# A change to a kernel

A Trainium2 kernel in raw Bass. Each change is traced through the code before it is run; then its result is given, and at the end why.

## The inputs

From the reference program:

~~~python
kernel_name = 'mk_vit_tower_d1_tok_img256_94b556'
~~~

The reference program's inputs, by name, type and shape:

~~~text
x: float32 [8, 3, 512, 512]
L0_tok_Wp: float32 [768, 256]
L0_tok_bp: float32 [256]
L0_tok_W1: float32 [2, 256]
L0_tok_b1: float32 [256]
L0_tok_W2: float32 [256, 256]
L0_tok_b2: float32 [256]
L0_attn_ln_gamma: float32 [256]
L0_attn_ln_beta: float32 [256]
L0_attn_W_qkv: float32 [768, 256]
L0_attn_W_gate: float32 [256, 256]
L0_attn_b_gate: float32 [256]
L0_attn_W_final: float32 [256, 256]
L0_attn_b_final: float32 [256]
L0_ffn_W1: float32 [256, 1024]
L0_ffn_b1: float32 [1024]
L0_ffn_Wg: float32 [1024, 8]
L0_ffn_bg: float32 [8]
L0_ffn_Wd: float32 [8, 1024, 256]
L0_ffn_bd: float32 [8, 256]
~~~

## The kernel

This version passes the check below. Parts that the changes do not touch are left out, as marked.

~~~python
from contextlib import ExitStack
import concourse.bass as bass
from concourse import mybir
F32 = mybir.dt.float32
F32R = mybir.dt.float32r
I32 = mybir.dt.int32
ALU = mybir.AluOpType
ACT = mybir.ActivationFunctionType
AX_X = mybir.AxisListType.X
P = 128
IMAGES = 8
TOKENS = 1024
TILES = TOKENS // P
ALL_TILES = IMAGES * TILES
D = 256
DC = D // P
KC = 3 * 16 * 16 // P
HALF = TOKENS // 2
HEADS, HD = 8, 32
GROUPS = HEADS // 4
STEPS = HEADS * TILES
HID = 1024
HC = HID // P
EXPERTS = 8
SLOTS = ALL_TILES + EXPERTS
# ... lines 26 to 30 left out
G_STEPS = STEPS // GROUPS
PR = 8
SR = 2
O_BANK, SPARE = 4, 6
EPS = 1e-5
SCALE = float(HD) ** -0.5
def vit_layer_kernel(nc, x, w_patch, pos_in, pos_w1, pos_w2, pos_bias, ln_gamma, ln_beta, w_qk, w_v,
# ... lines 38 to 42 left out
    with ExitStack() as ctx:
        def sem(name):
            return ctx.enter_context(nc.semaphore(name))
        def tensor(stack, name, shape, dt=F32):
            return stack.enter_context(nc.sbuf_tensor(name, shape, dt))
        ps = ctx.enter_context(nc.psum_tensor("ps", [P, 8, 512], F32))
        ident = tensor(ctx, "ident", [P, P])
        wf1 = tensor(ctx, "wf1", [P, 2, DC, HID], F32R)
        bf1 = tensor(ctx, "bf1", [P, HC])
        ones = tensor(ctx, "ones", [P, P], F32R)
        logits = tensor(ctx, "logits", [P, ALL_TILES, EXPERTS])
        up = tensor(ctx, "up", [P, P])
        rnk = tensor(ctx, "rnk", [P, EXPERTS])
        brt = tensor(ctx, "brt", [P, EXPERTS])
        sst = tensor(ctx, "sst", [P, SLOTS])
        tid = tensor(ctx, "tid", [P, ALL_TILES])
        col = tensor(ctx, "col", [P, P])
        sa = ExitStack()
        wp = tensor(sa, "wp", [P, KC, D])
        wqk = tensor(sa, "wqk", [P, DC, 2 * D])
        wv = tensor(sa, "wv", [P, DC, D])
        wg = tensor(sa, "wg", [P, DC, D])
        wfin = tensor(sa, "wfin", [P, DC, D])
        wr = tensor(sa, "wr", [P, HC, 32])
        posb = tensor(sa, "posb", [P, TILES, D])
        vecs = tensor(sa, "vecs", [P, 3, DC])
        gamma, beta, bgate = vecs[:, 0, :], vecs[:, 1, :], vecs[:, 2, :]
        hbgate = tensor(sa, "hbgate", [P, DC])
        bfin = tensor(sa, "bfin", [P, D])
        pick = tensor(sa, "pick", [P, EXPERTS])
        xt = tensor(sa, "xt", [P, 2, KC, P])
        hres = tensor(sa, "hres", [P, 2, TILES, D])
        a = tensor(sa, "a", [P, TILES, D])
# ... lines 76 to 90 stand in the diff
        gate = tensor(sa, "gate", [P, DC, TOKENS])
        staged = tensor(sa, "staged", [P, STAGED, HALF])
        turned = ExitStack()
        nt = tensor(turned, "nt", [P, DC, TOKENS])
        pr = tensor(turned, "pr", [P, PR, TOKENS])
        turned.close()
        rear = ExitStack()
        nt_high = tensor(rear, "nt_high", [P, DC, TOKENS], F32R)
        nt_low = tensor(rear, "nt_low", [P, DC, TOKENS], F32R)
        lt = tensor(rear, "lt", [P, 4, HALF])[:, 0, :]
        ht = tensor(rear, "ht", [P, HC, HALF])
        rear.close()
        posin = pr[0:3, 0, :]
        posw1 = pr[0:3, 1, 0:D]
        sa.close()
# ... lines 106 to 110 left out
        wd = tensor(sc, "wd", [P, 2, EXPERTS, HC, D], F32R)
        bd = tensor(sc, "bd", [P, EXPERTS, D], F32R)
        sb = ExitStack()
        wd_raw = tensor(sb, "wd_raw", [P, WD_BUFFERS, HC // 2, D])
# ... lines 115 to 129 left out
        place_f = tensor(sb, "place_f", [P, ALL_TILES])
        low_i = tensor(sb, "low_i", [P, ALL_TILES], I32)
        bd_raw = tensor(sb, "bd_raw", [EXPERTS, D])
        bd_parts = tensor(sb, "bd_parts", [EXPERTS, 2, D], F32R)
        sb.close()
        hg = tensor(sc, "hg", [P, 2, 2, HC, P], F32R)
# ... lines 136 to 145 stand in the diff
                     "row_in4 row_in5 gt_mm hg_high hg_low y_mm y_ready y_out0 y_out1 slots_in").split():
# ... lines 147 to 153 stand in the diff
        wd_in = [S[f"wd_in{i}"] for i in range(WD_BUFFERS)]
        def wd_piece(part, m):
# ... lines 156 to 164 stand in the diff
        def hold(eng, name, value):
            if not isinstance(value, int):
                value = eng.to_reg(value)
# ... lines 168 to 178 stand in the diff
                body(j)
        QK1_AT = {m: divmod(m, 2) for m in range(8)}
        EMBED_AT = {8 + m: divmod(m, 3) for m in range(24)}
        GATE_AT = {G_STEPS + 3 + m: divmod(m, 2) for m in range(4)}
        TURN_AT = {G_STEPS + 7 + j: j for j in range(8)}
        QK0_AT = {G_STEPS + 17 + 3 * j + c: (j, c) for j in range(4) for c in range(2)}
        LOW1_AT = {k + 2: j for k, (j, c) in QK1_AT.items() if c == 1}
        LOW0_AT = {k + 2: j for k, (j, c) in QK0_AT.items() if c == 1}
        NORM_AT = {2 + t: t for t in range(TILES)}
        SCALE_AT = {4 * i + 4: i for i in range(15) if i != 7}
        WEIGH_AT = {k: [(i, j) for i in range(15) if i != 7 for j in range(4)
                        if k == min(4 * i + 5 + j // 2 * 2, (i // TILES + 1) * G_STEPS - 1)] for k in range(STEPS)}
        assert max(EMBED_AT) < G_STEPS and max(LOW0_AT) < STEPS
# ... lines 192 to 205 stand in the diff
            def load_rest(b):
                for t in range(2, TILES):
                    hold(sp, "emb_mm", b * TILES + t - 1)
                    load_tile(b, t)
            def store_hidden(b, u):
                hf, kg, t = u // 8, u // 4 % 2, u % 4
                hold(sp, "hu_read", b * 16 + u + 1)
                sp.dma_start(rows_view[b, :, 4 * hf + t, kg * HALF:(kg + 1) * HALF], staged[:, u % STAGED, :]
                             ).then_inc(row_out[u % STAGED], 16)
            def load_stack(b, g, rear):
# ... lines 216 to 233 stand in the diff
                    for t in range(2):
                        hold(sp, "emb_mm", b * TILES + 7 + t)
                        load_tile(b + 1, t)
                    load_rest(b + 1)
                load_stack(b, 1, before)
                if before:
                    for u in range(4, 16):
                        store_hidden(b - 1, u)
            over_images(sp, image)
            for u in range(16):
                store_hidden(IMAGES - 1, u)
            sp.wait_ge(S["lg_done"], 2 * IMAGES)
            sp.wait_ge(S["h_out"], 16 * IMAGES)
            for i in range(STAGED):
                sp.wait_ge(row_out[i], 16 * IMAGES * 16 // STAGED)
            sp.dma_start(bd_raw[:], b_down).then_inc(S["bd_raw_in"], 16)
            def load_down(j):
                for i in range(WD_BUFFERS):
                    hold(sp, "wd_low", j * WD_BUFFERS + i + 1 - WD_BUFFERS)
                    sp.dma_start(wd_raw[:, i], w_down[j * WD_BUFFERS + i]).then_inc(wd_in[i], 16)
            over_pairs(sp, WD_PIECES // WD_BUFFERS, load_down)
            sp.wait_ge(S["bd_low"], 1)
            sp.wait_ge(S["bd_zero"], 1)
            for part in range(2):
                for e in range(EXPERTS):
                    sp.dma_start(bd[part:part + 1, e, :].bitcast(F32), bd_parts[e:e + 1, part, :].bitcast(F32)
                                 ).then_inc(S["bd_in"], 16)
            for i in range(2):
                sp.wait_ge(y_out[i], 16 * (SLOTS // 2))
        @block.gpsimd
# ... lines 264 to 281 stand in the diff
                                        ).then_inc(S["ha_ready"], 1)
# ... lines 283 to 298 stand in the diff
            nc.gpsimd.tensor_tensor(bd_parts[:, 1], bd_raw[:], bd_parts[:, 0].bitcast(F32), ALU.subtract
                                    ).then_inc(S["bd_low"], 1)
            def split_down(j):
                for i in range(WD_BUFFERS):
                    m = j * WD_BUFFERS + i
                    hold(pool, "wd_high", m + 1)
                    nc.gpsimd.tensor_tensor(wd_piece(1, m), wd_raw[:, i], wd_piece(0, m).bitcast(F32), ALU.subtract
# ... lines 306 to 308 left out
            pool.wait_ge(S["h_out"], 16 * IMAGES)
            pool.wait_ge(S["bd_in"], 16 * 2 * EXPERTS)
            for i in range(STAGED):
                pool.wait_ge(row_out[i], 16 * IMAGES * 16 // STAGED)
# ... lines 313 to 326 left out
                scatter_rows(s)
                if 1 <= s <= SLOTS - RING:
                    gather_rows(s + RING - 1)
        @block.tensor
        def _(pe):
# ... lines 332 to 353 stand in the diff
                    last = mm(spare(t)[:, 0:D], xt[:, t % 2, k, :], wp[:, k, :], start=(k == 0), stop=(k == KC - 1))
                if part == 2:
# ... lines 356 to 362 stand in the diff
                for t in range(4):
                    last = nc.tensor.transpose(spare(j)[:, t * P:(t + 1) * P],
                                               src[:, 4 * hf + t, c * P:(c + 1) * P], ident[:])
                last.then_inc(S["tr_mm"], 1)
            def project(b, g, j, c):
                hf, w = j // 2, j % 2
                if j >= 2 and c == 0:
                    wait(pe, "qk_lo", b * 8 + 4 * g + j - 1)
                last = mm(spare(j), wqk[:, c, w * D + g * P:w * D + (g + 1) * P],
                          nt[:, c, hf * HALF:(hf + 1) * HALF], start=(c == 0), stop=(c == DC - 1))
                if c == DC - 1:
# ... lines 374 to 381 stand in the diff
                    last = mm(ps[:, 2 * (k % SR) + j, :], stq[:, hh, i * P:(i + 1) * P],
                              stk[:, hh, j * 512:(j + 1) * 512], start=True, stop=True)
                last.then_inc(S["score_mm"], 1)
            def weigh(b, gi, j):
                i = gi % TILES
                if j == 0:
                    wait(pe, "vs_ready", b * 16 + gi + 1)
                    if i == 0:
                        wait(pe, "og_ready", b * 4 + 2 * (gi // TILES))
                for hh in range(4):
                    last = mm(ps[32 * hh:32 * hh + 32, O_BANK + j // 2, (j % 2) * D:(j % 2 + 1) * D], vs[:, gi % 2, hh, :],
                              pr[:, (4 * gi + hh) % PR, j * D:(j + 1) * D],
                              start=(i == 0 and j % 2 == 0), stop=(i == TILES - 1), skip_group_check=True)
                if j == 3:
                    last.then_inc(S["pv_mm"], 1)
            def values(b, pair):
                if pair == 0:
                    wait(pe, "qk_lo", b * 8 + 4)
                for j in (2 * pair, 2 * pair + 1):
                    if j >= 2:
                        wait(pe, "v_read", b * 4 + j - 1)
                    for t in range(2):
                        for c in range(DC):
                            last = mm(spare(j)[:, t * D:(t + 1) * D], nt[:, c, (2 * j + t) * P:(2 * j + t + 1) * P],
                                      wv[:, c, :], start=(c == 0), stop=(c == DC - 1), skip_group_check=True)
                    last.then_inc(S["v_mm"], 1)
            def gates(b, c2, hf, c):
                last = mm(spare(hf), wg[:, c, c2 * P:(c2 + 1) * P],
                          at[:, c, hf * HALF:(hf + 1) * HALF], start=(c == 0), stop=(c == DC - 1))
                if c == DC - 1:
                    last.then_inc(S["g_mm"], 1)
            def final(b):
                wait(pe, "og_ready", b * 4 + 4)
                for j in range(4):
                    if j >= 2:
                        wait(pe, "fin_h", b * 4 + j - 1)
                    elif isinstance(b, int) and b == IMAGES - 1:
                        wait(pe, "g_tanh", b * 4 + 3 + j)
                    else:
                        wait(pe, "v_read", b * 4 + 7 + j)
                    for t in range(2):
                        for c in range(DC):
                            last = mm(spare(j)[:, t * D:(t + 1) * D], gate[:, c, (2 * j + t) * P:(2 * j + t + 1) * P],
                                      wfin[:, c, :], start=(c == 0), stop=(c == DC - 1), skip_group_check=True)
                    last.then_inc(S["fin_mm"], 1)
            def norm_turn(b, exps):
                wait(pe, "xn_ready", b + 1)
                for j in range(4):
                    hf, c = j // 2, j % 2
                    if j % 2 == 0:
                        wait(pe, "exp_done", exps - 1 + j // 2)
                    for t in range(4):
                        last = nc.tensor.transpose(ps[:, j, t * P:(t + 1) * P],
                                                   n[:, 4 * hf + t, c * P:(c + 1) * P], ident[:])
                    last.then_inc(S["xt_mm"], 1)
            def hidden(b, hf, k, bank):
                half = slice(hf * HALF, (hf + 1) * HALF)
                for c in range(DC):
# ... lines 440 to 442 left out
                    last = mm(spare(bank), w_low, nt_high[:, c, half], start=False, stop=(c == DC - 1))
                last.then_inc(S["ff_mm"], 1)
            def partial_logits(b, hf, bank):
                wait(pe, "ff_act", b * 16 + 8 * hf + 8)
                for k in range(HC):
                    cg = 32 * (k % 4)
                    last = mm(spare(bank)[cg:cg + 32, :], wr[:, k, :], ht[:, k, :], start=(k < 4), stop=(k >= 4))
                last.then_inc(S["lg_mm"], 1)
            def turn_logits(b, hf, bank):
                wait(pe, "lt_ready", b * 2 + hf + 1)
                for t in range(4):
                    last = mm(spare(bank)[:, t * EXPERTS:(t + 1) * EXPERTS], lt[:, t * P:(t + 1) * P], pick[:],
                              start=True, stop=True)
                last.then_inc(S["lg2_mm"], 1)
            def turn_hidden(b, u):
# ... lines 458 to 461 left out
                for q in range(4):
                    last = nc.tensor.transpose(ps[:, u % 4, q * P:(q + 1) * P],
                                               ht[:, 4 * kg + q, t * P:(t + 1) * P], ident[:])
                last.then_inc(S["hu_mm"], 1)
            def router(b):
# ... lines 467 to 480 left out
                        wait(pe, "lg_done", b * 2 + 1)
                    else:
                        wait(pe, "ff_act", b * 16 + 8 + (k - 1 if k > 2 else 1))
                    hidden(b, 1, k, 1 if k == 1 else k)
                    turn_hidden(b, 4 + k)
# ... lines 486 to 503 stand in the diff
                    for j in range(4):
                        weigh(b - 1, 15, j)
                values(b, 1)
                if before:
                    final(b - 1)
                for j in range(2):
                    if before:
# ... lines 511 to 513 left out
                    for c in range(DC):
                        gates(b, 0, j, c)
                for k in range(STEPS):
                    if k == G_STEPS:
                        if after:
                            wait(pe, "emb_h", (b + 1) * TILES + TILES)
                        else:
                            wait(pe, "qk_lo", b * 8 + 8)
                        if before:
                            norm_turn(b - 1, b * STEPS + G_STEPS)
# ... lines 524 to 527 left out
                    if before and k in (G_STEPS, G_STEPS + 1):
                        wait(pe, "hu_read", b * 16 + 2 * (k - G_STEPS) - 2)
# ... lines 530 to 534 left out
                    if k in QK1_AT:
                        j, c = QK1_AT[k]
                        if j < 2 and c == 0:
                            wait(pe, "g_tanh", b * 4 + 1 + j)
                        project(b, 1, j, c)
                    if after and k in EMBED_AT:
                        t, part = EMBED_AT[k]
# ... lines 542 to 549 left out
                    if after and k in TURN_AT:
                        if TURN_AT[k] < 2:
                            wait(pe, "g_tanh", b * 4 + 3 + TURN_AT[k])
# ... lines 553 to 564 left out
            pe.wait_ge(S["fin_h"], IMAGES * 4)
# ... lines 566 to 570 left out
            pe.wait_ge(S["hu_read"], 16 * IMAGES)
            oh_flat = oh[:].rearrange("p t e -> p (t e)")
            mm(ps[:, 0, :], up[:], oh_flat, start=True, stop=True)
            mm(ps[:, 1, :], ones[:].bitcast(F32), oh_flat, start=True, stop=True).then_inc(S["r_mm"], 1)
            def sort(j, first, last):
                for i in range(2):
                    wait(pe, "val_ready", j * 2 + i + 1)
                    for t in range(8):
                        done = mm(ps[:, 2, 0:2 * SLOTS], row_hot[:, i, t, :], slot_val[:, i, t],
                                  start=(first and i == 0 and t == 0), stop=(last and i == 1 and t == 7),
                                  skip_group_check=True)
# ... lines 582 to 589 left out
            def turn_rows(s):
                for c in range(2):
# ... lines 592 to 594 left out
                    for q in range(4):
                        last = nc.tensor.transpose(ps[:, 2 * (s % 2) + c, q * P:(q + 1) * P],
                                                   rows[:, s % RING, (4 * c + q) * P:(4 * c + q + 1) * P], ident[:])
                    last.then_inc(S["gt_mm"], 1)
            def expert_rows(s):
                wait(pe, "y_ready", s - 1)
                e = pe.value_load(slot_expert[0:1, s:s + 1], min_val=0, max_val=EXPERTS - 1)
                o = ps[:, 4 + s % 2, 0:D]
                for k in range(HC):
                    if k % 4 == 0:
                        wait(pe, "hg_low", 2 * s + k // 4 + 1)
                    for h_part, w_part in ((0, 0), (0, 1), (1, 0)):
                        mm(o, hg[:, s % 2, h_part, k, :], wd[:, w_part, bass.ds(e, 1), k, :],
                           start=(k == 0 and h_part == w_part), stop=False)
                mm(o, ones[:], bd[:, bass.ds(e, 1), :], start=False, stop=True).then_inc(S["y_mm"], 1)
# ... lines 610 to 612 left out
                if s + 1 < SLOTS:
                    turn_rows(s + 1)
                expert_rows(s)
        @block.scalar
        def _(act):
# ... lines 618 to 632 stand in the diff
                if w < 2:
                    actv(nt[:, w, hf * HALF:(hf + 1) * HALF], spare(j), ACT.Identity,
                         bias=beta[:, w:w + 1], scale=gamma[:, w:w + 1]).then_inc(S["tr_read"], 1)
                else:
                    actv(at[:, w - 2, hf * HALF:(hf + 1) * HALF], spare(j), ACT.Identity).then_inc(S["tr_read"], 1)
            def high(b, g, j):
# ... lines 639 to 648 stand in the diff
                wait(act, "g_mm", b * 4 + 2 * c + hf + 1)
                actv(gate[:, c, hf * HALF:(hf + 1) * HALF], spare(hf), ACT.Tanh,
                     bias=hbgate[:, c:c + 1], scale=0.5).then_inc(S["g_tanh"], 1)
            def stage_hidden(b, u):
                wait(act, "hu_mm", b * 16 + u + 1)
                if u >= STAGED:
                    wait(act, row_out[u % STAGED], 16 * (b * (16 // STAGED) + u // STAGED))
                actv(staged[:, u % STAGED, :], ps[:, u % 4, :], ACT.Identity).then_inc(S["hu_read"], 1)
            def router(b):
                for j in range(4):
                    wait(act, "xt_mm", b * 4 + j + 1)
                    actv(nt_high[:, j % 2, (j // 2) * HALF:(j // 2 + 1) * HALF], ps[:, j, :], ACT.Identity).then_inc(S["xt_high"], 1)
                for hf in range(2):
                    for k in range(HC):
# ... lines 663 to 667 left out
                        actv(ht[:, k, :], spare(bank), ACT.Gelu, bias=bf1[:, k:k + 1]).then_inc(S["ff_act"], 1)
                        if hf == 1 or k >= 4:
                            stage_hidden(b, 8 * hf + k - 4)
                for u in range(12, 16):
                    stage_hidden(b, u)
            for j in range(8):
# ... lines 674 to 679 stand in the diff
                    wait(act, "vs_ready", b * 16)
                    actv(v[:, 2 * j:2 * j + 2, :].rearrange("p t d -> p (t d)"), spare(j), ACT.Identity,
                         scale=0.5).then_inc(S["v_read"], 1)
                if before:
                    wait(act, "fin_mm", b * 4)
                for hf in range(2):
                    gated_tanh(b, 0, hf)
                for k in range(STEPS):
                    if k == G_STEPS and before:
                        router(b - 1)
                    wait(act, "max_done", b * STEPS + k + 1)
                    if before and k == G_STEPS + 2:
                        wait(act, "lg2_mm", b * 2)
                    if before and k == G_STEPS + 4:
# ... lines 694 to 696 left out
                    actv(pr[:, k % PR, :], ps[:, 2 * (k % SR):2 * (k % SR) + 2, :].rearrange("p a n -> p (a n)"),
                         ACT.Exp, bias=nmax[:, k % 16:k % 16 + 1], accum_out=rsum[:, k % 16:k % 16 + 1]
                         ).then_inc(S["exp_done"], 1)
# ... lines 700 to 711 left out
            router(IMAGES - 1)
            act.wait_ge(S["r_exp"], 1)
            actv(ee[:], ee[:], ACT.Exp).then_inc(S["r_exp"], 1)
            act.wait_ge(S["bd_raw_in"], 16)
            actv(bd_parts[:, 0], bd_raw[:], ACT.Identity).then_inc(S["bd_high"], 1)
            def high_down(j):
                for i in range(WD_BUFFERS):
                    wait(act, wd_in[i], j * 16 + 16)
                    actv(wd_piece(0, j * WD_BUFFERS + i), wd_raw[:, i], ACT.Identity).then_inc(S["wd_high"], 1)
            over_pairs(act, WD_PIECES // WD_BUFFERS, high_down)
            act.wait_ge(S["wd_low"], WD_PIECES)
            for s in range(SLOTS):
                for c in range(2):
# ... lines 725 to 727 left out
                    actv(hg[:, s % 2, 0, 4 * c:4 * c + 4, :].rearrange("p k n -> p (k n)"),
                         ps[:, 2 * (s % 2) + c, :], ACT.Identity).then_inc(S["hg_high"], 1)
        @block.vector
        def _(dve):
            V = nc.vector
# ... lines 733 to 774 stand in the diff
                V.scalar_tensor_tensor(
                    qk[:, w, 1, hf * HALF:(hf + 1) * HALF], spare(j), SCALE if w == 0 else 1.0,
                    qk[:, w, 0, hf * HALF:(hf + 1) * HALF].bitcast(F32), ALU.mult, ALU.subtract
                ).then_inc(S["qk_lo"], 1)
            def scale_v(b, gi):
                g, i = gi // TILES, gi % TILES
                col = (4 * gi) % 16
                wait(dve, "exp_done", b * STEPS + 4 * gi + 4)
                V.reciprocal(rinv[:, gi % 2, :], rsum[:, col:col + 4]).then_inc(S["rinv_done"], 1)
                wait(dve, "rinv_done", b * 16 + gi + 1)
                wait(dve, "pv_mm", b * 16 + gi - 1)
                V.tensor_tensor(vs[:, gi % 2], v[:, i, g * P:(g + 1) * P].rearrange("p (a d) -> p a d", a=4),
                                rinv[:, gi % 2, :, None].broadcast_to([P, 4, HD]), ALU.mult).then_inc(S["vs_ready"], 1)
            def gated(b, g):
                wait(dve, "pv_mm", b * 16 + 8 * (g + 1))
                wait(dve, "g_tanh", b * 4 + 2 * (g + 1))
                for j in range(2):
                    piece = gate[:, g, j * 512:(j + 1) * 512]
                    V.scalar_tensor_tensor(piece, piece, 1.0, ps[:, O_BANK + j, :], ALU.add, ALU.mult
                                           ).then_inc(S["og_ready"], 1)
            def added(b, par):
# ... lines 796 to 804 left out
            def norm_3(b, par, t):
                if t == 0:
                    wait(dve, "tr_mm", b * 8 + 16 if not isinstance(b, int) or b < IMAGES - 1 else b * 8 + 8)
                    hold(dve, "rstd3", b + 1)
                last = V.tensor_scalar(n[:, t, :], hres[:, par, t, :], mv[:, 2, t, 0:1], rstd[:, 2, t:t + 1],
                                       ALU.subtract, ALU.mult)
                if t == TILES - 1:
                    last.then_inc(S["xn_ready"], 1)
            def low_norm(b):
                for j in range(4):
                    piece = slice((j // 2) * HALF, (j // 2 + 1) * HALF)
                    wait(dve, "xt_high", b * 4 + j + 1)
                    V.tensor_tensor(nt_low[:, j % 2, piece], ps[:, j, :], nt_high[:, j % 2, piece].bitcast(F32), ALU.subtract
                                    ).then_inc(S["xt_read"], 1)
            def logit_sums(b, hf):
                wait(dve, "lg_mm", b * 2 + hf + 1)
                if hf == 1:
                    wait(dve, "lg2_mm", b * 2 + 1)
                V.tensor_copy(lt, spare(0)).then_inc(S["lt_ready"], 1)
            def keep_logits(b, hf):
                wait(dve, "lg2_mm", b * 2 + hf + 1)
# ... lines 826 to 838 stand in the diff
                    gated(b - 1, 1)
                    added(b - 1, 1 - par)
                    stats_3(b - 1, 1 - par)
                for k in range(STEPS):
                    if k == G_STEPS:
                        scale_v(b, 7)
                        if before:
# ... lines 846 to 857 stand in the diff
                                 ps[:, 2 * (k % SR):2 * (k % SR) + 2, :].rearrange("p a n -> p (a n)"),
                                 AX_X, negate=True).then_inc(S["max_done"], 1)
                    if before and k == G_STEPS + 1:
                        logit_sums(b - 1, 1)
                    if before and k == G_STEPS + 2:
# ... lines 863 to 865 left out
                    if before and k in NORM_AT:
                        norm_3(b - 1, 1 - par, NORM_AT[k])
                    if k in LOW1_AT:
                        low(b, 1, LOW1_AT[k])
                    if after and k in EMBED_AT and EMBED_AT[k][1] == 2:
                        embedded(b + 1, 1 - par, EMBED_AT[k][0])
# ... lines 872 to 874 left out
            last_b, last_par = IMAGES - 1, (IMAGES - 1) % 2
# ... lines 876 to 891 left out
            dve.wait_ge(S["lg_done"], 2 * IMAGES)
            dve.wait_ge(S["h_out"], 16 * IMAGES)
            for i in range(STAGED):
                dve.wait_ge(row_out[i], 16 * IMAGES * 16 // STAGED)
            link(V.tensor_tensor(logits[:], logits[:], brt[:, None, :].broadcast_to(wide), ALU.add))
            link(V.reduce_max(red[:, 0, :], logits[:], AX_X))
            V.tensor_tensor(ee[:], logits[:], red[:, 0, :, None].broadcast_to(wide), ALU.subtract).then_inc(S["r_exp"], 1)
# ... lines 899 to 904 left out
            V.tensor_tensor(oh[:], oh[:], red[:, 3, :, None].broadcast_to(wide), ALU.is_equal).then_inc(S["r_oh"], 1)
# ... lines 906 to 950 left out
            V.tensor_copy(slot_prob[:], ps[:, 2, SLOTS:2 * SLOTS]).then_inc(S["slots_in"], 1)
# ... lines 952 to 958 left out
            def expert_sum(s):
                stream = rows[:, s % RING, HID:ROW]
                wait(dve, "y_mm", s + 1)
                V.scalar_tensor_tensor(stream, ps[:, 4 + s % 2, 0:D], slot_prob[:, s:s + 1], stream,
                                       ALU.mult, ALU.add).then_inc(S["y_ready"], 1)
# ... lines 964 to 968 left out
def kernel(**inputs):
# ... lines 970 to 980 left out
    pos_in = np.stack([np.repeat(grid, 32), np.tile(grid, 32), np.ones(TOKENS, f32)])
    w_qkv = a["L0_attn_W_qkv"].T
    router = np.concatenate([a["L0_ffn_Wg"], np.zeros((HID, 32 - EXPERTS), f32)], 1)
    pick = np.tile(np.concatenate([np.eye(EXPERTS, dtype=f32), np.zeros((32 - EXPERTS, EXPERTS), f32)]), (4, 1))
    rank = np.tile((EXPERTS - np.arange(EXPERTS, dtype=f32)), (P, 1))
    tid = (np.arange(ALL_TILES)[None, :] * P + np.arange(P)[:, None] - ALL_TILES * P).astype(f32)
    arrays = {
# ... lines 988 to 1000 left out
        "b_final": c(np.tile(a["L0_attn_b_final"], (P, 1))),
# ... lines 1002 to 1004 left out
        "b_router": c(np.tile(a["L0_ffn_bg"], (P, 1))),
# ... lines 1006 to 1011 left out
        "slot_start": c(np.tile(np.arange(SLOTS, dtype=f32) * P, (P, 1))),
        "column": c(np.tile(np.arange(P, dtype=f32), (P, 1))),
# ... lines 1014 to 1021 left out
~~~

## The check

Each version is built for the chip and then run in the instruction-level simulator with its race detector on. The run must end, and the outputs must be finite and agree with the reference within bounds. A version can fail by a data race, a semaphore race, a deadlock, NaN or inf, wrong values, a read of memory that it has not written, or a refusal by the build. The simulator fills memory that was never written with NaN and refuses most reads of bytes that still belong to an earlier tile.

## Change 1, to the kernel above

~~~diff
--- before.py
+++ after.py
@@ -76,15 +76,15 @@
         n = tensor(sa, "n", [P, TILES, D])
         at = tensor(sa, "at", [P, DC, TOKENS])
         qk = tensor(sa, "qk", [P, 2, 2, TOKENS], F32R)
-        stq = tensor(sa, "stq", [96, 4, TOKENS], F32R)
-        stk = tensor(sa, "stk", [96, 4, TOKENS], F32R)
+        st = tensor(sa, "st", [96, 2, 4, TOKENS], F32R)
+        stq, stk = st[:, 0], st[:, 1]
         v = tensor(sa, "v", [P, TILES, D])
         vs = tensor(sa, "vs", [P, 2, 4, HD])
         bst = tensor(sa, "bst", [P, 3, TILES, 6])
         mv = tensor(sa, "mv", [P, 3, TILES, 2])
         rstd = tensor(sa, "rstd", [P, 3, TILES])
         vare = tensor(sa, "vare", [P, 3, TILES])
-        half_neg = tensor(sa, "half_neg", [P, TILES])
+        half_neg = tensor(sa, "half_neg", [P, 2, TILES])
         nmax = tensor(sa, "nmax", [P, 16])
         rsum = tensor(sa, "rsum", [P, 16])
         rinv = tensor(sa, "rinv", [P, 2, 4])
@@ -136,10 +136,10 @@
         rows = tensor(sc, "rows", [P, RING, ROW])
         sc.close()
         S = {}
-        for name in ("consts setup pos_in pos_mm pos_relu pos_mm2 pos_done x_in0 x_in1 emb_mm emb_h "
-                     "stats1 stats2 stats3 var1 var2 var3 eps1 eps2 eps3 rstd1 rstd2 rstd3 pow_ready "
+        for name in ("consts early setup pos_in0 pos_in1 x_first0 x_first1 x_first2 wp_in pos_mm pos_relu pos_mm2 pos_sum pos_done x_in0 x_in1 emb_mm emb_h "
+                     "stats1 stats3 var1 var3 eps1 eps3 rstd1 rstd3 pow_ready "
                      "a_ready n_ready xn_ready tr_mm tr_read h_sum ha_ready qk_mm qk_hi qk_lo v_mm v_read "
-                     "g_mm g_tanh stack0 stack1 score_mm max_done exp_done rinv_done vs_ready "
+                     "g_mm g_tanh stack00 stack01 stack02 stack03 stack10 stack11 stack12 stack13 score_mm max_done exp_done rinv_done vs_ready "
                      "pv_mm og_ready fin_mm fin_h h_out xt_mm xt_high xt_read ff_mm ff_act lg_mm lt_ready "
                      "lg2_mm lg_done bd_raw_in bd_high bd_low bd_in wd_in0 wd_in1 wd_in2 wd_in3 wd_high wd_low chain r_exp r_oh r_mm slots_ready hot_ready val_ready sort_mm "
                      "wf1_high hu_mm hu_read row_out0 row_out1 row_out2 row_out3 bd_zero row_in0 row_in1 row_in2 row_in3 "
@@ -147,7 +147,10 @@
             S[name] = sem(name)
         def both(name):
             return S[name + "0"], S[name + "1"]
-        x_in, stacked = both("x_in"), both("stack")
+        x_in = both("x_in")
+        stacked = [[S[f"stack{g}{hh}"] for hh in range(4)] for g in range(GROUPS)]
+        qk_parts = qk[:].rearrange("p w a t -> p (w a) t")
+        STACK = ((0, 3, 2), (1, 3, 1), (0, 4, 3))
         y_out = both("y_out")
         row_in = [S[f"row_in{i}"] for i in range(RING)]
         row_out = [S[f"row_out{i}"] for i in range(STAGED)]
@@ -156,9 +159,11 @@
             return wd[:, part].rearrange("p e k d -> p (e k) d")[:, bass.ds(m * (HC // 2), HC // 2), :]
         posr = nt
         posw2 = at[:, 0, 0:DC * D].rearrange("p (c d) -> p c d", c=DC)
-        posbias = at[0:2, 1, 0:D]
-        wf1_in = a[:].rearrange("p (c t) d -> p c (t d)", c=DC)
-        N_CONSTS = 20
+        posbias = at[:, 1, 0:2 * D].rearrange("p (a d) -> p a d", a=2)
+        x_first = pr[:, 2:7].rearrange("p a n -> p (a n)")[:, 0:(TILES - 2) * KC * P].rearrange(
+            "p (t k n) -> p t k n", t=TILES - 2, k=KC)
+        wf1_in = hres[:, 1].rearrange("p (c t) d -> p c (t d)", c=DC)
+        N_CONSTS, N_EARLY = 12, 7
         def wait(eng, name, value):
             if not isinstance(value, int) or value > 0:
                 eng.wait_ge(S[name] if isinstance(name, str) else name, value)
@@ -168,11 +173,8 @@
                 eng.wait_ge(S["setup"], 1)
             wait(eng, name, value)
         def over_images(eng, body):
-            body(0, 0, False, True)
-            with eng.Fori(0, (IMAGES - 2) // 2) as j:
-                body(j * 2 + 1, 1, True, True)
-                body(j * 2 + 2, 0, True, True)
-            body(IMAGES - 1, (IMAGES - 1) % 2, True, False)
+            for b in range(IMAGES):
+                body(b, b % 2, b > 0, b < IMAGES - 1)
         def over_pairs(eng, count, body):
             body(0)
             with eng.Fori(1, count) as j:
@@ -192,14 +194,18 @@
         block = ctx.enter_context(nc.Block())
         @block.sync
         def _(sp):
-            for dst, src in ((posin, pos_in), (posw1, pos_w1), (posw2, pos_w2), (posbias, pos_bias)):
-                sp.dma_start(dst, src).then_inc(S["pos_in"], 16)
-            for dst, src in ((wp[:], w_patch), (ident[:], identity), (vecs[:, 0, :], ln_gamma),
-                             (vecs[:, 1, :], ln_beta), (vecs[:, 2, :], b_gate), (wqk[:], w_qk), (wv[:], w_v),
-                             (wg[:], w_gate), (wfin[:], w_final), (bfin[:], b_final), (wf1_in, w_ffn1),
-                             (bf1[:], b_ffn1), (wr[:], w_router), (pick[:], pick_in), (up[:], upper),
-                             (rnk[:], rank), (brt[:], b_router), (sst[:], slot_start), (tid[:], token_id),
-                             (col[:], column)):
+            for dst, src in ((posin, pos_in), (posw1, pos_w1)):
+                sp.dma_start(dst, src).then_inc(S["pos_in0"], 16)
+            for t in range(2):
+                sp.dma_start(xt[:, t], x[0, t]).then_inc(x_in[t], 16)
+            for t in range(2, TILES):
+                sp.dma_start(x_first[:, t - 2], x[0, t]).then_inc(S[f"x_first{t // 2 - 1}"], 16)
+            for dst, src in ((vecs[:, 0, :], ln_gamma), (vecs[:, 1, :], ln_beta), (vecs[:, 2, :], b_gate),
+                             (ident[:], identity), (wqk[:], w_qk), (wv[:], w_v), (wg[:], w_gate)):
+                sp.dma_start(dst, src).then_inc(S["early"], 16)
+            for dst, src in ((bfin[:], b_final), (wf1_in, w_ffn1), (wfin[:], w_final), (bf1[:], b_ffn1),
+                             (wr[:], w_router), (pick[:], pick_in), (up[:], upper), (rnk[:], rank), (brt[:], b_router),
+                             (sst[:], slot_start), (tid[:], token_id), (col[:], column)):
                 sp.dma_start(dst, src).then_inc(S["consts"], 16)
             def load_tile(b, t):
                 sp.dma_start(xt[:, t % 2], x[b, t]).then_inc(x_in[t % 2], 16)
@@ -216,18 +222,13 @@
                 hold(sp, "qk_lo", b * 8 + 4 * (g + 1))
                 hold(sp, "score_mm", b * STEPS + g * G_STEPS)
                 for hh in range(4):
-                    for r in range(3):
-                        if rear and hh * 3 + r >= 8:
-                            store_hidden(b - 1, hh * 3 + r - 8)
-                        src = slice(32 * hh, 32 * hh + 32)
-                        dst = slice(32 * r, 32 * r + 32)
-                        sp.dma_start(stq[dst, hh, :].bitcast(F32), qk[src, 0, r % 2, :].bitcast(F32)
-                                     ).then_inc(stacked[g], 16)
-                        sp.dma_start(stk[dst, hh, :].bitcast(F32), qk[src, 1, r // 2, :].bitcast(F32)
-                                     ).then_inc(stacked[g], 16)
-            load_tile(0, 0)
-            load_tile(0, 1)
-            load_rest(0)
+                    if rear and hh == 3:
+                        for u in range(4):
+                            store_hidden(b - 1, u)
+                    src = slice(32 * hh, 32 * hh + 32)
+                    for r, (first, end, step) in enumerate(STACK):
+                        sp.dma_start(st[32 * r:32 * r + 32, :, hh, :].bitcast(F32),
+                                     qk_parts[src, first:end:step, :].bitcast(F32)).then_inc(stacked[g][hh], 16)
             def image(b, par, before, after):
                 load_stack(b, 0, False)
                 if after:
@@ -264,18 +265,22 @@
         def _(pool):
             nc.gpsimd.memset(half_neg[:], -0.5).then_inc(S["pow_ready"], 1)
             pool.wait_ge(S["pow_ready"], 1)
-            def root(ln, b):
-                hold(pool, f"var{ln}", b + 1)
-                nc.gpsimd.tensor_scalar(vare[:, ln - 1], mv[:, ln - 1, :, 1], EPS, None, ALU.add
-                                        ).then_inc(S[f"eps{ln}"], 1)
-                wait(pool, f"eps{ln}", b + 1)
-                nc.gpsimd.tensor_tensor(rstd[:, ln - 1], vare[:, ln - 1], half_neg[:], ALU.pow
-                                        ).then_inc(S[f"rstd{ln}"], 1)
+            def root_1(b):
+                hold(pool, "var1", b + 1)
+                nc.gpsimd.tensor_scalar(vare[:, 0], mv[:, 0, :, 1], EPS, None, ALU.add).then_inc(S["eps1"], 1)
+                nc.gpsimd.tensor_scalar(vare[:, 1], mv[:, 0, :, 1], 1.0 + EPS, EPS * EPS, ALU.mult, ALU.add
+                                        ).then_inc(S["eps1"], 1)
+                wait(pool, "eps1", 2 * b + 2)
+                nc.gpsimd.tensor_tensor(rstd[:, 0:2], vare[:, 0:2], half_neg[:], ALU.pow).then_inc(S["rstd1"], 1)
+            def root_3(b):
+                hold(pool, "var3", b + 1)
+                nc.gpsimd.tensor_scalar(vare[:, 2], mv[:, 2, :, 1], EPS, None, ALU.add).then_inc(S["eps3"], 1)
+                wait(pool, "eps3", b + 1)
+                nc.gpsimd.tensor_tensor(rstd[:, 2], vare[:, 2], half_neg[:, 0], ALU.pow).then_inc(S["rstd3"], 1)
             def front(b, par):
-                root(1, b)
-                root(2, b)
+                root_1(b)
                 h = hres[:, par]
-                hold(pool, "n_ready", b + 1)
+                hold(pool, "a_ready", b + 1)
                 nc.gpsimd.tensor_tensor(h, h, a[:], ALU.add).then_inc(S["h_sum"], 1)
                 wait(pool, "h_sum", b + 1)
                 nc.gpsimd.tensor_tensor(h, h, bfin[:, None, :].broadcast_to([P, TILES, D]), ALU.add
@@ -283,16 +288,17 @@
             def store_rear(b, par):
                 hold(pool, "fin_h", b * 4 + 4)
                 nc.gpsimd.dma_start(rows_view[b, :, :, HID:ROW], hres[:, par]).then_inc(S["h_out"], 16)
+            pool.wait_ge(S["consts"], 16 * N_CONSTS)
             front(0, 0)
             def image(b, par, before, after):
                 if before:
-                    root(3, b - 1)
+                    root_3(b - 1)
                 if before:
                     store_rear(b - 1, 1 - par)
                 if after:
                     front(b + 1, 1 - par)
             over_images(pool, image)
-            root(3, IMAGES - 1)
+            root_3(IMAGES - 1)
             store_rear(IMAGES - 1, (IMAGES - 1) % 2)
             pool.wait_ge(S["bd_high"], 1)
             nc.gpsimd.memset(bd[:].bitcast(F32), 0.0).then_inc(S["bd_zero"], 1)
@@ -332,22 +338,39 @@
             mm = nc.tensor.matmul
             def spare(j):
                 return ps[:, SPARE + j % 2, :]
-            pe.wait_ge(S["pos_in"], 16 * 4)
+            def position(t):
+                o = ps[:, 4 + t // 2, (t % 2) * D:(t % 2 + 1) * D]
+                for c in range(DC):
+                    last = mm(o, posr[:, c, t * P:(t + 1) * P], posw2[:, c, :], start=(c == 0), stop=(c == DC - 1),
+                              skip_group_check=True)
+                last.then_inc(S["pos_mm2"], 1)
+            def first_embed(t):
+                if t < 2:
+                    wait(pe, x_in[t], 16)
+                elif t % 2 == 0:
+                    wait(pe, f"x_first{t // 2 - 1}", 32)
+                source = xt[:, t] if t < 2 else x_first[:, t - 2]
+                for k in range(KC):
+                    last = mm(ps[:, t // 2, (t % 2) * D:(t % 2 + 1) * D], source[:, k, :], wp[:, k, :],
+                              start=(k == 0), stop=(k == KC - 1), skip_group_check=True)
+                last.then_inc(S["emb_mm"], 1)
+            pe.wait_ge(S["pos_in0"], 16 * 2)
             for c in range(DC):
                 for hf in range(2):
-                    mm(ps[:, 2 * c + hf, :], posw1[:, c * P:(c + 1) * P], posin[:, hf * HALF:(hf + 1) * HALF],
+                    mm(ps[:, 4 + 2 * c + hf, :], posw1[:, c * P:(c + 1) * P], posin[:, hf * HALF:(hf + 1) * HALF],
                        start=True, stop=True).then_inc(S["pos_mm"], 1)
+            pe.wait_ge(S["wp_in"], 16)
+            for t in range(4):
+                first_embed(t)
+            pe.wait_ge(S["pos_in1"], 16 * 2)
             pe.wait_ge(S["pos_relu"], 4)
-            pe.wait_ge(S["setup"], 1)
-            for t in range(TILES):
-                o = ps[:, 4 + t // 2, (t % 2) * D:(t % 2 + 1) * D]
-                for c in range(DC):
-                    mm(o, posr[:, c, t * P:(t + 1) * P], posw2[:, c, :], start=(c == 0), stop=False, skip_group_check=True)
-                mm(o, ones[0:2, :].bitcast(F32), posbias, start=False, stop=True, skip_group_check=True).then_inc(S["pos_mm2"], 1)
-            pe.wait_ge(S["pos_done"], 4)
+            for t in range(4):
+                position(2 * t)
+                position(2 * t + 1)
+                first_embed(t + 4)
             def embed(b, t, part):
                 if part == 0:
-                    wait(pe, x_in[t % 2], b * 64 + 16 * (t // 2 + 1))
+                    wait(pe, x_in[t % 2], b * 64 - 32 + 16 * (t // 2))
                     if t >= 2:
                         wait(pe, "emb_h", b * TILES + t - 1)
                 for k in range(2 * part, 2 * part + 2):
@@ -356,7 +379,7 @@
                     last.then_inc(S["emb_mm"], 1)
             def turn(b, j):
                 hf, w = j // 4, j % 4
-                wait(pe, "n_ready", b + 1)
+                wait(pe, ("n_ready", "a_ready")[w // 2], b + 1)
                 if j >= 2:
                     wait(pe, "tr_read", b * 8 + j - 1)
                 src, c = (n, a)[w // 2], w % 2
@@ -374,8 +397,8 @@
                     last.then_inc(S["qk_mm"], 1)
             def score(b, k):
                 g, i, hh = k // G_STEPS, (k % G_STEPS) // 4, k % 4
-                if k % G_STEPS == 0:
-                    wait(pe, stacked[g], (b * 24 + 24) * 16)
+                if k % G_STEPS < 4:
+                    wait(pe, stacked[g][hh], (b + 1) * 3 * 16)
                 if k >= SR:
                     wait(pe, "exp_done", b * STEPS + k - SR + 1)
                 for j in range(2):
@@ -486,18 +509,16 @@
                 for u in range(12, 16):
                     turn_hidden(b, u)
             def front_start(b):
-                for t in range(TILES):
-                    for part in range(3):
-                        embed(b, t, part)
-                wait(pe, "emb_h", b * TILES + TILES)
+                wait(pe, "pos_done", 4)
                 for j in range(8):
                     turn(b, j)
                 wait(pe, "tr_read", b * 8 + 8)
                 for j in range(4):
                     for c in range(DC):
                         project(b, 0, j, c)
+            pe.wait_ge(S["early"], 16 * N_EARLY)
+            front_start(0)
             pe.wait_ge(S["consts"], 16 * N_CONSTS)
-            front_start(0)
             def image(b, par, before, after):
                 values(b, 0)
                 if before:
@@ -618,15 +639,13 @@
             actv = nc.scalar.activation
             def spare(j):
                 return ps[:, SPARE + j % 2, :]
+            nc.scalar.dma_start(wp[:], w_patch).then_inc(S["wp_in"], 16)
+            nc.scalar.dma_start(posw2, pos_w2).then_inc(S["pos_in1"], 16)
+            nc.scalar.dma_start(posbias, pos_bias[None, :, :].broadcast_to([P, 2, D])).then_inc(S["pos_in1"], 16)
             for j in range(4):
                 act.wait_ge(S["pos_mm"], j + 1)
-                actv(posr[:, j // 2, (j % 2) * HALF:(j % 2 + 1) * HALF], ps[:, j, :], ACT.Relu).then_inc(S["pos_relu"], 1)
-            for j in range(4):
-                act.wait_ge(S["pos_mm2"], 2 * j + 2)
-                actv(posb[:, 2 * j:2 * j + 2, :].rearrange("p t d -> p (t d)"), ps[:, 4 + j, :], ACT.Identity
-                     ).then_inc(S["pos_done"], 1)
-            act.wait_ge(S["consts"], 16 * N_CONSTS)
-            actv(wf1[:, 0], wf1_in, ACT.Identity).then_inc(S["wf1_high"], 1)
+                actv(posr[:, j // 2, (j % 2) * HALF:(j % 2 + 1) * HALF], ps[:, 4 + j, :], ACT.Relu).then_inc(S["pos_relu"], 1)
+            act.wait_ge(S["early"], 16 * N_EARLY)
             def turned(b, j):
                 hf, w = j // 4, j % 4
                 wait(act, "tr_mm", b * 8 + j + 1)
@@ -639,10 +658,11 @@
                 hf, w = j // 2, j % 2
                 wait(act, "qk_mm", b * 8 + 4 * g + j + 1)
                 if j == 0:
-                    if g == 0:
-                        wait(act, stacked[1], b * 24 * 16)
-                    else:
-                        wait(act, stacked[0], (b * 24 + 24) * 16)
+                    for hh in range(4):
+                        if g == 0:
+                            wait(act, stacked[1][hh], b * 3 * 16)
+                        else:
+                            wait(act, stacked[0][hh], (b + 1) * 3 * 16)
                 actv(qk[:, w, 0, hf * HALF:(hf + 1) * HALF], spare(j), ACT.Identity,
                      scale=(SCALE if w == 0 else 1.0)).then_inc(S["qk_hi"], 1)
             def gated_tanh(b, c, hf):
@@ -674,6 +694,8 @@
                 turned(0, j)
             for j in range(4):
                 high(0, 0, j)
+            act.wait_ge(S["consts"], 16 * N_CONSTS)
+            actv(wf1[:, 0], wf1_in, ACT.Identity).then_inc(S["wf1_high"], 1)
             def image(b, par, before, after):
                 for j in range(4):
                     wait(act, "v_mm", b * 4 + j + 1)
@@ -733,42 +755,40 @@
             def spare(j):
                 return ps[:, SPARE + j % 2, :]
             V.memset(ones[:].bitcast(F32), 1.0).then_inc(S["setup"], 1)
-            dve.wait_ge(S["consts"], 16 * N_CONSTS)
+            dve.wait_ge(S["pos_in1"], 16 * 2)
+            V.tensor_tensor(posbias[:, 0], posbias[:, 0], posbias[:, 1], ALU.add).then_inc(S["pos_sum"], 1)
+            dve.wait_ge(S["early"], 16 * N_EARLY)
             V.tensor_scalar(hbgate[:], bgate, 0.5, None, ALU.mult).then_inc(S["setup"], 1)
-            dve.wait_ge(S["setup"], 2)
-            dve.wait_ge(S["wf1_high"], 1)
-            V.tensor_tensor(wf1[:, 1], wf1_in, wf1[:, 0].bitcast(F32), ALU.subtract
-                            ).then_inc(S["setup"], 1)
             def stats(src, b, ln):
                 for t in range(TILES):
                     last = V.bn_stats(bst[:, ln - 1, t, :], src[:, t, :])
                 last.then_inc(S[f"stats{ln}"], 1)
+                aggregate(b, ln)
+            def aggregate(b, ln):
                 hold(dve, f"stats{ln}", b + 1)
                 for t in range(TILES):
                     last = V.bn_aggr(mv[:, ln - 1, t, :], bst[:, ln - 1, t, :])
                 last.then_inc(S[f"var{ln}"], 1)
             def normalise(dst, src, b, ln, done):
-                hold(dve, f"rstd{ln}", b + 1)
+                hold(dve, "rstd1", b + 1)
                 for t in range(TILES):
-                    last = V.tensor_scalar(dst[:, t, :], src[:, t, :], mv[:, ln - 1, t, 0:1],
-                                           rstd[:, ln - 1, t:t + 1], ALU.subtract, ALU.mult)
+                    last = V.tensor_scalar(dst[:, t, :], src[:, t, :], mv[:, 0, t, 0:1], rstd[:, ln - 1, t:t + 1],
+                                           ALU.subtract, ALU.mult)
                 last.then_inc(S[done], 1)
             def embedded(b, par, t):
-                wait(dve, "emb_mm", b * TILES + t + 1)
+                wait(dve, "emb_mm", b * TILES + (t + 1 if b else t // 2 * 2 + 2))
                 if t == 0:
                     wait(dve, "h_out", b * 16 - 16)
-                V.tensor_tensor(hres[:, par, t, :], spare(t)[:, 0:D], posb[:, t, :], ALU.add).then_inc(S["emb_h"], 1)
+                source = spare(t)[:, 0:D] if b else ps[:, t // 2, (t % 2) * D:(t % 2 + 1) * D]
+                V.tensor_tensor(hres[:, par, t, :], source, posb[:, t, :], ALU.add).then_inc(S["emb_h"], 1)
             def norm_1(b, par):
                 wait(dve, "emb_h", b * TILES + TILES)
                 stats(hres[:, par], b, 1)
-                normalise(a, hres[:, par], b, 1, "a_ready")
-            def stats_2(b):
-                wait(dve, "a_ready", b + 1)
-                stats(a, b, 2)
-            def norm_2(b, before):
+            def norm_2(b, par, before):
                 if before:
                     wait(dve, "xt_mm", b * 4 - 4)
-                normalise(n, a, b, 2, "n_ready")
+                normalise(n, hres[:, par], b, 2, "n_ready")
+                normalise(a, hres[:, par], b, 1, "a_ready")
             def low(b, g, j):
                 hf, w = j // 2, j % 2
                 wait(dve, "qk_hi", b * 8 + 4 * g + j + 1)
@@ -826,13 +846,26 @@
                 V.tensor_copy(logits[:, bass.ds(b * TILES + 4 * hf, 4), :],
                               spare(hf)[:, 0:4 * EXPERTS].rearrange("p (t e) -> p t e", e=EXPERTS)
                               ).then_inc(S["lg_done"], 1)
+            dve.wait_ge(S["pos_sum"], 1)
+            dve.wait_ge(S["setup"], 2)
             for t in range(TILES):
+                if t % 2 == 0:
+                    wait(dve, "pos_mm2", t + 2)
+                    V.tensor_tensor(posb[:, t:t + 2, :], ps[:, 4 + t // 2, :].rearrange("p (t d) -> p t d", t=2),
+                                    posbias[:, 0, None, :].broadcast_to([P, 2, D]), ALU.add).then_inc(S["pos_done"], 1)
+                    wait(dve, "pos_done", t // 2 + 1)
                 embedded(0, 0, t)
-            norm_1(0, 0)
-            stats_2(0)
-            norm_2(0, False)
+                if t >= 1:
+                    wait(dve, "emb_h", t)
+                    V.bn_stats(bst[:, 0, t - 1, :], hres[:, 0, t - 1, :])
+            wait(dve, "emb_h", TILES)
+            V.bn_stats(bst[:, 0, TILES - 1, :], hres[:, 0, TILES - 1, :]).then_inc(S["stats1"], 1)
+            aggregate(0, 1)
+            norm_2(0, 0, False)
             for j in range(4):
                 low(0, 0, j)
+            dve.wait_ge(S["wf1_high"], 1)
+            V.tensor_tensor(wf1[:, 1], wf1_in, wf1[:, 0].bitcast(F32), ALU.subtract).then_inc(S["setup"], 1)
             def image(b, par, before, after):
                 if before:
                     scale_v(b - 1, 15)
@@ -846,12 +879,11 @@
                             low_norm(b - 1)
                         if after:
                             norm_1(b + 1, 1 - par)
-                            stats_2(b + 1)
                         if before:
                             logit_sums(b - 1, 0)
                             keep_logits(b - 1, 0)
                         if after:
-                            norm_2(b + 1, before)
+                            norm_2(b + 1, 1 - par, before)
                         gated(b, 0)
                     wait(dve, "score_mm", b * STEPS + k + 1)
                     V.reduce_max(nmax[:, k % 16:k % 16 + 1],
~~~

### Trace

1. Hunks in order.
- H1: `stq`, `stk` become views of `st` [96,2,4,1024]; `half_neg` is [P,2,8].
- H2: semaphores `early`, `pos_in0/1`, `x_first0..2`, `wp_in`, `pos_sum`, `stack00..13` added; the `*2` layer-norm ones removed.
- H3: `stacked[g][hh]`, `qk_parts`, `STACK`.
- H4: `posbias` [P,2,D] in `at[:,1]`; `x_first` in `pr[:,2:7]`; `wf1_in` in `hres[:,1]`; counts 12 and 7.
- H5: `over_images` unrolled.
- H6, H7: SP prologue regrouped; `load_stack` issues 3 DMAs per head.
- H8, H9: Pool `root_1`, `root_3`; `front` waits on `a_ready`.
- H10 to H13: PE `position`, `first_embed`, banks 0-7; new waits in `embed`, `turn`, `score`, `front_start`.
- H14 to H16: ACT issues three DMAs, Relu from banks 4-7, `high` waits, `wf1` copy moved.
- H17 to H19: DVE `posbias` sum, `posb` add, norms merged, `wf1` low part moved.

2. Counts. `early` lists 7 DMAs, `consts` 12, matching the constants. `x_in[t]` gets 16 for image 0, then 64 per image. `embed(1,0)` waits 64-32=32; `embed(1,7)` 32+48=80=16+64; `embed(7,6)` 448-32+48=464=16+384+64. `x_first{i}` gets two DMAs, waited at 32. All agree.

3. `STACK` over parts 0=q high, 1=q low, 2=k high, 3=k low: (0,3,2) gives 0,2; (1,3,1) gives 1,2; (0,4,3) gives 0,3. The old code used q `r % 2` = 0,1,0 and k `r // 2` = 0,0,1. Same pairs. Each `stacked[g][hh]` gains 48 per image; `score` waits `(b+1)*48` at k%32 = 0..3, where hh = k%4. `high` at j==0 waits on all four heads of the previous stack before overwriting `qk`. `store_hidden` u=0..3 is still issued once each.

4. Does an old access under Fori relied on `hold`'s register branch? With ints `hold` reduces to `wait`; skipped values ≤0 have nothing to wait for. PE read of `ones` in the removed `pe.wait_ge(setup,1)` block is gone with the bias matmul; later `ones` reads follow DVE increments issued after the memset.

5. PSUM prologue. First position matmuls write banks 4-7; Relu reads them after `pos_mm`; `position` writes bank 4+t//2 after `pos_relu` 4. PE order: embed 0-3 (banks 0,1), then position 0,1 (bank 4), embed 4 (bank 2), position 2,3 (bank 5), embed 5 (bank 2), 4,5 (bank 6), embed 6 (bank 3), 6,7 (bank 7), embed 7 (bank 3). DVE reads bank 4+t//2 after `pos_mm2` t+2, both halves done. `embedded(0,0,t)` waits `emb_mm` t//2*2+2: t=4 gives 6, t=6 gives 8, so each bank is complete. A second `start=True` in a bank clears bits, not data, and the earlier group is finished. `turn` writes banks 6,7 after `pos_done` 4. Banks 0-3 are next written by `score`, after `n_ready`, which follows `emb_h` 8. No bank is shared in flight.

6. Aliases. `posr` is `nt`, rewritten by `turned` after `tr_mm`, which follows all `position` matmuls in PE order (MATMULs complete in program order per the Trainium skill, "TensorE: Matmul & The Clock Gate"). `posw2`=`at[:,0,0:512]` closes likewise. `posbias`=`at[:,1,0:512]` is overwritten by `turned(0,3)`, whose transposes follow `pos_done` 4, the last `posbias` read. `x_first` needs 6*6*128=4608 ≤ 5120 floats, clear of `posin`, `posw1` in slots 0,1; the Exp into `pr` follows `score_mm`. `xt` reload for image 1 holds `emb_mm` 7 and 8.

7. `wf1_in` in `hres[:,1]`: [P,2,1024] fits 8*256. Readers: ACT copy after `consts`; DVE subtract after `wf1_high`, incrementing `setup` to 3. Next writer: `embedded(1,1,t)` on DVE, `hres[:,1,t]`. Is this same-engine write-after-read ordered? The wait `h_out` 0 is skipped; the old `setup` link is gone, nothing printed waits `setup` 3. `embedded(1,..)` waits `emb_mm` 9, issued on PE at k=10, after `score(0,k)` waits `exp_done`, which follows `max_done`, incremented by DVE `reduce_max` issued after the subtract. The chain rests on a later DVE completion implying the earlier one; the VectorE queue is strict FIFO (Trainium skill, "PSUM — Partial Sum Buffer"). PE reads of `wf1[:,1]` in `router` follow `xn_ready`, a later DVE increment. Closed on that order.

8. DVE same-engine reads. `posbias` sum: `pos_sum` wait. `posb`: `pos_done` wait. `bn_stats(t-1)`: `emb_h` t. `aggregate` holds `stats1` 1, set by the last `bn_stats`. `mv` reads in `normalise` come through `var1` then `rstd1`. Each has its semaphore.

9. Pool. `eps1` gains 2 per image; the wait is 2b+2, needing both. `front` writes h after `a_ready`, the last DVE read of `hres[:,par]`, since n is normalised first. `bfin` is covered by the new `consts` wait; that wait delays `root_1(0)` but depends only on SP DMAs issued without waits, so no cycle. Does `a` get overwritten while Pool reads it? `normalise(a, b+1)` waits `rstd1` b+2, after `h_sum` b+1 waited on Pool. PE reads of `a` and `n` in `turn(b)` precede the `score_mm` waits that DVE passes before k=32. `vare` rewrite follows `var1`, which DVE raises after holding the previous `rstd1`.

10. Values. a=(h-m)·r, r=(v+ε)^-½; a has mean about 0 and variance v/(v+ε). The second norm gives (h-m)/sqrt(v+ε(v+ε)) = (h-m)/sqrt(v(1+ε)+ε²), which is `vare[:,1]`. The old code applied no affine between the two norms, so the identity holds. The old bias matmul summed two rows of `pos_bias` with `ones[0:2]`; the DVE add sums the same two rows.

11. Legality. `posb` add has one PSUM input, 512 floats of one bank. The broadcast DMA repeats only its source, with 128 outermost, from the ACT queue, no cast. Stack DMAs are F32 bitcasts, partition from dim 0, step 4096 floats inside the row. The diff does not touch the host arrays, so `pos_bias` stays [2,D]. About 12 more semaphores. SBUF growth is 32 bytes per partition.

12. Early consumers. `ident`, `wqk`, `wv`, `wg`: PE waits `early`; ACT waits `early` for `gamma`, `beta`. `wfin`, `wr`, `pick`: PE waits `consts` before the images; `bf1` after ACT's `consts` wait. DVE lost its `consts` wait but passes `wf1_high`, raised after ACT's, covering `brt`, `rnk`, `sst`. Deadlock check at k=32: `norm_1` needs `emb_h`, own engine; `norm_2` needs `rstd1` from Pool `front(b+1)`, after `store_rear(b-1)`, as before. Lines 542-549, 553-564 and 700-711 are left out.

13. No certain fault appears. The riskiest new access is `embedded(1,1,t)` overwriting `wf1_in`, closed by `emb_mm` through `exp_done` and `max_done`; next is the unrolled program's size at build. The forecast is a pass.

Verdict before the run: it passes the check (chance of passing: 77 in 100).

### Result

The version passed the check. It also gave the right result on a Trainium2 chip.

## Why change 1 passed

A near version failed with a data race:

~~~text
PsumBankConflict: PSUM bank conflict (core 0): DVE READ(ps) and the earlier PE WRITE(ps) both use PSUM bank 4, partitions 0-31, and nothing orders them: the earlier instruction is PE instruction #40 and engine DVE is only synchronized with PE instructions through #32.
Prior Instruction I-1599 :  PE Matmult out=[dt.float32@ps_set+2304:[[4096, 128], [1, 256]]] in=[dt.float32@at_set+256:[[2048, 128], [1, 256]], dt.float32@nt_set+1152:[[2048, 128], [1, 128]]] start_tensor_calc=False stop_tensor_calc=True tile_size=(128, 128) tile_position=(0, 0)  update:S[pos_mm2]++1
[cut]
~~~

From that version to this one:

~~~diff
--- before.py
+++ after.py
@@ -366,6 +366,6 @@
             pe.wait_ge(S["pos_relu"], 4)
             for t in range(4):
-                position(t)
-                position(t + 4)
+                position(2 * t)
+                position(2 * t + 1)
                 first_embed(t + 4)
             def embed(b, t, part):
@@ -764,4 +764,6 @@
                     last = V.bn_stats(bst[:, ln - 1, t, :], src[:, t, :])
                 last.then_inc(S[f"stats{ln}"], 1)
+                aggregate(b, ln)
+            def aggregate(b, ln):
                 hold(dve, f"stats{ln}", b + 1)
                 for t in range(TILES):
@@ -775,5 +777,5 @@
                 last.then_inc(S[done], 1)
             def embedded(b, par, t):
-                wait(dve, "emb_mm", b * TILES + t + 1)
+                wait(dve, "emb_mm", b * TILES + (t + 1 if b else t // 2 * 2 + 2))
                 if t == 0:
                     wait(dve, "h_out", b * 16 - 16)
@@ -847,14 +849,17 @@
             dve.wait_ge(S["pos_sum"], 1)
             dve.wait_ge(S["setup"], 2)
-            for t in range(4):
-                wait(dve, "pos_mm2", 2 * t + 2)
-                for half in (t, t + 4):
-                    last = V.tensor_tensor(posb[:, half, :], ps[:, 4 + half // 2, (half % 2) * D:(half % 2 + 1) * D],
-                                           posbias[:, 0], ALU.add)
-                last.then_inc(S["pos_done"], 1)
-            wait(dve, "pos_done", 4)
             for t in range(TILES):
+                if t % 2 == 0:
+                    wait(dve, "pos_mm2", t + 2)
+                    V.tensor_tensor(posb[:, t:t + 2, :], ps[:, 4 + t // 2, :].rearrange("p (t d) -> p t d", t=2),
+                                    posbias[:, 0, None, :].broadcast_to([P, 2, D]), ALU.add).then_inc(S["pos_done"], 1)
+                    wait(dve, "pos_done", t // 2 + 1)
                 embedded(0, 0, t)
-            norm_1(0, 0)
+                if t >= 1:
+                    wait(dve, "emb_h", t)
+                    V.bn_stats(bst[:, 0, t - 1, :], hres[:, 0, t - 1, :])
+            wait(dve, "emb_h", TILES)
+            V.bn_stats(bst[:, 0, TILES - 1, :], hres[:, 0, TILES - 1, :]).then_inc(S["stats1"], 1)
+            aggregate(0, 1)
             norm_2(0, 0, False)
             for j in range(4):
~~~

The tightest place is the prologue's use of PSUM banks 4 to 7. `position` puts two tiles in one bank, `ps[:, 4 + t // 2, (t % 2) * D:(t % 2 + 1) * D]`. The rule comes from the Trainium skill, "PSUM — Partial Sum Buffer": two engines on one bank and quadrant collide even on disjoint columns, so the guard goes by bank.

This version issues `position(2 * t)` and `position(2 * t + 1)` together, and DVE reads the whole bank after `wait(dve, "pos_mm2", t + 2)`. At t = 0, 2, 4, 6 the counts 2, 4, 6, 8 finish banks 4, 5, 6, 7.

The near version issued `position(t)` and `position(t + 4)`, the order 0, 4, 1, 5. Its `wait(dve, "pos_mm2", 2 * t + 2)` passed at count 2, with tiles 0 and 4 done, and DVE read bank 4. Tile 1, the other half of bank 4, is only count 3. The message fits: a DVE read against a PE write in bank 4, 256 columns wide, the closing matmul that updates `pos_mm2`. It is the last matmul of `position(1)`: the output offset 2304 is 4·512 + 256, the second half of bank 4, and `nt_set+1152` is 1024 + 128, which is c = 1, t = 1.

Banks 0 to 3 are guarded alike by `t // 2 * 2 + 2` in `embedded`; no run shown here removes that wait alone.

The trace in hindsight. Step 5 decided it: it listed the PE order bank by bank and matched the waits on `pos_mm2` (t+2) and `emb_mm` (6 at t=4, 8 at t=6) to finished banks.

Step 7 holds. The count 9 at k=10 recounts right. The call to `score` in the loop is left out, but the chain does not need `score(0,10)`: the scores of earlier steps from k=2 on already wait on `exp_done`. Step 11 is right that `pos_bias` is [2,D]: its host line is left out, but the old code loaded it into `at[0:2, 1, 0:D]`. Its "About 12 more semaphores" is false: 16 names are added and 7 removed, 9 more in all. Step 12 holds on printed lines for `brt`, through ACT's `consts` wait and DVE's `wf1_high` wait; the readers of `rnk` and `sst` are left out.

The result settles both doubts of step 13: the overwrite of `wf1_in` raised no race, and the unrolled program was built.

To carry over. When a change packs two matmul outputs into one PSUM bank or reorders the matmuls that fill them, list the bank each semaphore count completes. Check that a reader's wait covers every PE write that can still be in flight to that bank, not only the columns it reads.
